# A change to a kernel

A Trainium2 kernel in raw Bass. Each change is traced through the code before it is run; then its result is given, and at the end why.

## The inputs

From the reference program:

~~~python
kernel_name = 'mk_vit_tower_d1_tok_img2048_r4_cd74d9'
~~~

The reference program's inputs, by name, type and shape:

~~~text
x: float32 [16, 256, 64, 2]
L0_tok_log_dt: float32 [256]
L0_tok_B_ri: float32 [256, 64, 2]
L0_tok_inv_A_real: float32 [256, 64]
L0_tok_A_imag: float32 [256, 64]
L0_attn_w_qkv: float32 [512, 1536]
L0_attn_b_qkv: float32 [1536]
L0_attn_pool_q: float32 [4, 512]
L0_attn_w_lm_qkv: float32 [512, 1536]
L0_attn_b_lm_qkv: float32 [1536]
L0_attn_w_lm_out: float32 [512, 512]
L0_attn_b_lm_out: float32 [512]
L0_attn_w_l2t_q: float32 [512, 512]
L0_attn_b_l2t_q: float32 [512]
L0_attn_w_l2t_out: float32 [512, 512]
L0_attn_b_l2t_out: float32 [512]
L0_attn_w_lm_kv: float32 [512, 1024]
L0_attn_b_lm_kv: float32 [1024]
L0_attn_w_out: float32 [512, 512]
L0_attn_b_out: float32 [512]
L0_attn_w_gate: float32 [512, 32]
L0_attn_b_gate: float32 [32]
L0_ffn_w_gate: float32 [2048, 512]
L0_ffn_w_up: float32 [2048, 512]
L0_ffn_w_down: float32 [512, 2048]
~~~

## The kernel

This version passes the check below. Parts that the changes do not touch are left out, as marked.

~~~python
import math
from contextlib import ExitStack, contextmanager
import concourse.bass as bass
import numpy as np
from concourse import mybir
ALU = mybir.AluOpType
ACT = mybir.ActivationFunctionType
AX = mybir.AxisListType
F32 = mybir.dt.float32
BF16 = mybir.dt.bfloat16
FP8 = mybir.dt.float8e4
U32 = mybir.dt.uint32
P = 128
BATCH = 16
# ... lines 15 to 17 left out
H = 32
# ... lines 19 to 24 left out
I = 2048
KC = D // P
# ... lines 27 to 69 left out
    def __init__(self, eng, sem, per=0, turn=None):
        self.eng, self.sem, self.per, self.turn, self.n = eng, sem, per, turn, 0
# ... lines 72 to 81 left out
class PerTile:
    def __init__(self, sem, per=1):
        self.sem, self.per = sem, per
    def credit(self, eng):
        eng.sem_inc(self.sem, 2 * self.per)
    def upto(self, t, j=None):
        return t * self.per + (2 * self.per + (self.per if j is None else j))
    def done(self, t, back):
        return t * self.per + (3 - back) * self.per
def tokenizer(nc, A, consts_d, h_d):
# ... lines 92 to 94 left out
    with ctx:
        def sb(name, shape, dt=F32):
            return ctx.enter_context(nc.sbuf_tensor(name, shape, dt))
        def sem(name):
            return nc.alloc_semaphore(name)
# ... lines 100 to 168 left out
        def _(act):
# ... lines 170 to 177 left out
            for ri in range(2):
                for a in range(2):
                    src = xin[:, a].rearrange("p c (n r) -> p c n r", r=2)[:, :, :, ri]
                    for e in range(2):
                        ins = act.activation(xdup[:, ri, a, :, e * NST:(e + 1) * NST], src, ACT.Copy)
                    ins.then_inc(s_xd, 1)
            for k in range(16):
                ri, q, a = k // 8, k % 4, (k % 8) // 4
                act.wait_ge(s_xtr, k + 1)
                act.activation(X[:, ri, a * P:(a + 1) * P, 4 * q:4 * q + 4],
                               ps[(k + 2) % 8][:].rearrange("p (q t) -> p t q", q=4), ACT.Copy).then_inc(s_ev, 1)
# ... lines 189 to 196 left out
            def phases(ch):
                if ch >= 2:
                    act.wait_ge(nf_ready, ch - 1)
                for t in range(CH):
                    ins = act.activation(ph[:, ch % 2, t], c("iota_a"), ACT.Copy,
                                         scale=par[:, 1, ch * CH + t:ch * CH + t + 1])
                ins.then_inc(ph_ready, 1)
            def tokens(ch):
# ... lines 205 to 207 left out
                for k in range(2):
                    ins = act.activation(hs[:, ch % 2, 8 * k:8 * k + 8], ps[ch % 2 * 2 + k][:].rearrange(
                        "p (t a) -> p t a", t=8), ACT.Copy)
# ... lines 211 to 224 left out
        def _(dve):
# ... lines 226 to 237 left out
            st.mark(dve.tensor_scalar(mz, zr, -1.0, 1.0, ALU.mult, ALU.add))
            st.mark(dve.tensor_scalar(pz, zr, 1.0, None, ALU.add))
# ... lines 240 to 243 left out
            st.mark(dve.tensor_tensor(dd, dd, zz, ALU.add))
            st.mark(dve.tensor_tensor(nn, nn, zz, ALU.add))
# ... lines 246 to 267 left out
            st(dve.tensor_tensor(gim, gim, t2, ALU.add))
# ... lines 269 to 276 left out
            for sel, turn in ((s1, 0.25), (s2, 0.5)):
                st(dve.tensor_scalar(t1, u, -2.0, turn, ALU.mult, ALU.add))
                st(dve.tensor_tensor(t1, t1, sel, ALU.mult))
                st(dve.tensor_tensor(u, u, t1, ALU.add))
            st(dve.tensor_scalar(t1, zi, 0.0, None, ALU.is_lt))
            st(dve.tensor_scalar(t1, t1, -2.0, 1.0, ALU.mult, ALU.add))
# ... lines 283 to 295 left out
            st(dve.tensor_scalar(c64[:, 2], par[:, 1], 64.0, ROUND, ALU.mult, ALU.add))
# ... lines 297 to 300 left out
            for w in range(2):
                st(dve.tensor_scalar(W[:, w], WB, c("off_w")[:, w:w + 1], ROUND, ALU.add, ALU.add))
# ... lines 303 to 318 left out
            st(dve.tensor_tensor(Pb[:, 0], Pb[:, 0], WA, ALU.add))
# ... lines 320 to 322 left out
            def fractions(ch):
# ... lines 324 to 326 left out
                st(dve.tensor_scalar(nf[:, ch % 2], ph[:, ch % 2], c("off_r"), ROUND, ALU.add, ALU.add))
# ... lines 328 to 330 left out
            for ch in range(NCH):
# ... lines 332 to 340 left out
                dve.tensor_tensor(L[:, u, 0], L[:, u, 0], L[:, u, 1], ALU.add).then_inc(l_ready, 1)
# ... lines 342 to 380 left out
class PoolAttention:
    def __init__(self, nc, ctx, name):
        def sb(n, shape, dt=F32):
            return ctx.enter_context(nc.sbuf_tensor(f"{name}_{n}", shape, dt))
        def count(n, per=1):
            return PerTile(nc.alloc_semaphore(f"{name}_{n}"), per)
# ... lines 387 to 392 left out
        self.zeroed = nc.alloc_semaphore(f"{name}_zeroed")
        self.scores = count("scores")
        self.max = count("max")
        self.exp = count("exp")
        self.prob = count("prob")
        self.ptp = count("ptp")
        self.ptc = count("ptc")
        self.sums = count("sums")
        self.read = count("read")
        self.lm = count("lm")
    def credits(self, pe, act, dve):
        for eng, counts in ((pe, (self.scores, self.ptp, self.sums)), (act, (self.exp, self.ptc)),
                            (dve, (self.max, self.prob, self.read, self.lm))):
            if eng is not None:
                for q in counts:
                    q.credit(eng)
# ... lines 409 to 426 left out
    def scalar_copy(self, act, t, bank):
        act.wait_ge(self.ptp.sem, self.ptp.upto(t))
        act.wait_ge(self.sums.sem, self.sums.done(t, 1))
        for b in range(2):
            ins = act.activation(self.pT[b * S:(b + 1) * S, b], bank[b * S:(b + 1) * S, P:2 * P], ACT.Copy)
# ... lines 432 to 438 left out
    def vector_pick(self, dve, t, bank, headm, out):
        dve.wait_ge(self.sums.sem, self.sums.upto(t))
        dve.wait_ge(self.lm.sem, self.lm.done(t, 1))
# ... lines 442 to 445 left out
        for b in range(2):
            ins = dve.tensor_reduce(out(b), self.lmx[:, :, b].rearrange("p c h m -> p c m h"), AX.X, ALU.add)
        ins.then_inc(self.lm.sem, 1)
def attention_local(nc, A, K, h_s, q_s, k_s, v_s, o_s):
    ctx = ExitStack()
    with ctx:
        def sb(name, shape, dt=F32):
            return ctx.enter_context(nc.sbuf_tensor("al_" + name, shape, dt))
        def sem(name):
            return nc.alloc_semaphore("al_" + name)
        def count(name, per=1):
            return PerTile(sem(name), per)
# ... lines 458 to 503 left out
        hx_in = [count(f"hx_in{u}", 16) for u in range(2)]
        st_r, xn_r, xt_p, xT_r, vg_a, vg_b, vs_r, v_r, tg_r = (count(n) for n in (
            "stc", "xnc", "xtp", "xTc", "vga", "vgb", "vsc", "vc", "tgc"))
        k_p, q_p, kr_r, qr_r, ks_r, qs_r = (count(n) for n in ("kp", "qp", "ropek", "ropeq", "ksum", "qsum"))
        qT_p, qT_r, kT_p, kT_r, kbd_r, pv_p, o_r = (count(n) for n in (
            "qTp", "qTc", "kTp", "kTc", "kbdc", "pvp", "oc"))
        s_p = count("sp", 4)
        mx_r = count("mxc")
        sub_r = count("sub", 2)
        exp_r = count("exp", 4)
        pt_p = count("ptp", 4)
        pt_a = count("pta", 4)
        bk_r, bq_r, bv_r = (count(n) for n in ("bias_k", "bias_q", "bias_v"))
        s_bits = sem("bits")
        v_out, qk_out, o_out = ([count(f"{n}_out{T}", per) for T in range(2)] for n, per in (
            ("v", 16), ("qk", 32), ("o", 16)))
        s_d = sem("s_d")
        s_dset = sem("s_dset")
        s_tick = sem("s_tick")
        wq_in, wx_r, wv_r, we_r = count("wq_in", 48), count("wx"), count("wv"), count("we")
        wq_r, wt_p, wt_r = count("wq", 3), count("wtp", 3), count("wtr", 3)
# ... lines 525 to 531 left out
        def weight_targets(n):
            return (K.wgT[:, :, bass.ds(n * P, P)], K.wuT[:, :, bass.ds(n * P, P)],
                    K.wdT[:, bass.ds((n // 4) * KC, KC), bass.ds((n % 4) * P, P)])
# ... lines 535 to 540 left out
        def _(sp):
            for q in (*hx_in, *v_out, *qk_out, *o_out):
                q.credit(sp)
# ... lines 544 to 562 left out
            wq_in.credit(sp)
            def weights(n):
                sp.wait_ge(wv_r.sem, wv_r.done(n, 1))
# ... lines 566 to 572 left out
            def element(i, last=False):
                for T in range(2):
                    t = i * 2 + T
                    row = lambda x: x[bass.ds(t, 1)].rearrange("a p d -> (a p) d")
                    sp.wait_ge(v_r.sem, v_r.upto(t))
                    sp.dma_start(row(v_s), v[:, T]).then_inc(v_out[T].sem, 16)
                    sp.wait_ge(kT_r.sem, kT_r.upto(t))
                    sp.dma_start(row(k_s), kT[:, T].rearrange("p c t -> p (c t)")).then_inc(qk_out[T].sem, 16)
                    sp.wait_ge(qT_r.sem, qT_r.upto(t))
                    sp.dma_start(row(q_s), qT[:, T].rearrange("p c t -> p (c t)")).then_inc(qk_out[T].sem, 16)
                    if last:
                        pass
                    elif T == 0:
                        weights(i + 1)
                    else:
                        for U in range(2):
                            sp.wait_ge(xn_r.sem, xn_r.upto(i * 2 + 4 + U))
                            tokens(i + 3, U)
                    sp.wait_ge(o_r.sem, o_r.upto(t))
                    sp.dma_start(row(o_s), o[:, T]).then_inc(o_out[T].sem, 16)
            with sp.Fori(0, BATCH - 1) as i:
                element(i)
            element(BATCH - 1, True)
# ... lines 596 to 601 left out
        def _(pool):
            pool.memset(vbd[:], 0.0).then_inc(s_pset, 1)
            pool.memset(att.pT[:], 0.0).then_inc(att.zeroed, 1)
            ks_r.credit(pool)
            qs_r.credit(pool)
            def rope_sums(t):
                for part, ready, free, out in ((1, kr_r, kT_p, ks_r), (0, qr_r, qT_p, qs_r)):
                    pool.wait_ge(ready.sem, ready.upto(t))
                    pool.wait_ge(free.sem, free.done(t, 1))
                    heads = slice(part * H, (part + 1) * H)
                    pool.tensor_tensor(qk[:, part * D:(part + 1) * D].rearrange("p (h d) -> p h d", d=DH), r1[:, heads],
                                       r2[:, heads], ALU.add).then_inc(out.sem, 1)
# ... lines 614 to 619 left out
            def rounded(n, units, ls):
                pool.wait_ge(we_r.sem, we_r.upto(n))
                for u in units:
                    ls(pool.tensor_tensor(qv[:, u], qv[:, u], qe[:, u], ALU.add))
# ... lines 624 to 627 left out
            wv_r.credit(pool)
            wq_r.credit(pool)
            scaled(0)
            rope_sums(0)
            def element(i, last=False):
                ls = Steps(pool, s_pw, 6, i)
                for T in range(2):
                    pool.wait_ge(s_p.sem, s_p.upto(i * 2 + T))
                    rounded(i, (range(2), range(2, 3))[T], ls)
                    if last and T == 1:
                        continue
                    rope_sums(i * 2 + T + 1)
                    if T == 1:
                        scaled(i + 1)
                ls.end()
            with pool.Fori(0, BATCH - 1) as i:
                element(i)
            element(BATCH - 1, True)
        @block.scalar
        def _(act):
            for q in (xn_r, xT_r, vs_r, v_r, tg_r, qT_r, kT_r, kbd_r, exp_r, pt_a, wt_r, bk_r, bq_r, bv_r):
                q.credit(act)
# ... lines 650 to 652 left out
            def turned(t, T):
                act.wait_ge(xt_p.sem, xt_p.upto(t))
                act.activation(xT[:, T].rearrange("p c t -> p (c t)"), ps[:, 6], ACT.Copy).then_inc(xT_r.sem, 1)
            def normalised(t, T):
                act.wait_ge(xt_p.sem, xt_p.done(t, 2))
                act.activation(xn[:, T], hx[:, T], ACT.Identity, bias=nmr[:, T:T + 1], scale=y1[:, T:T + 1]
                               ).then_inc(xn_r.sem, 1)
            def values(t, i, T):
                act.wait_ge(vg_a.sem, vg_a.upto(t))
                act.wait_ge(v_out[T].sem, v_out[T].done(i, 1))
                act.activation(v[:, T, 0:half], ps[:, 2, 0:half], ACT.Copy)
                act.wait_ge(qr_r.sem, qr_r.done(t, 1))
                act.activation(tg[:], ps[:, 2, half:half + H], ACT.Tanh, scale=0.5).then_inc(tg_r.sem, 1)
                act.wait_ge(vg_b.sem, vg_b.upto(t))
                act.activation(v[:, T, half:], ps[:, 3, 0:half], ACT.Copy).then_inc(vs_r.sem, 1)
            def paired_values(t, T):
                act.wait_ge(vs_r.sem, vs_r.upto(t))
                vx = v[:, T].rearrange("p (c g r d) -> p g c r d", c=KC, g=4, r=2)
                for b in range(2):
                    for r in range(2):
                        ins = act.activation(vbd[r * S:(r + 1) * S, T, b, :, :, r, 0:DH],
                                             vx[b * S:(b + 1) * S, :, :, r], ACT.Copy)
                ins.then_inc(v_r.sem, 1)
            def weights_out(i, u, bank):
                act.wait_ge(wt_p.sem, wt_p.upto(i, u + 1))
                act.activation(weight_targets(i)[u], (ps[:, bank] if u == 1 else half_bank(bank)).rearrange(
                    "p (k r) -> p k r", k=KC), ACT.Copy
                               ).then_inc(wt_r.sem, 1)
            def key_bias():
                act.activation(ps[:, 5], bias_rows[:, D:2 * D], ACT.Copy).then_inc(bk_r.sem, 1)
            def query_bias():
                act.activation(ps[:, 4], bias_rows[:, 0:D], ACT.Copy).then_inc(bq_r.sem, 1)
            def value_bias():
                act.activation(ps[:, 2, 0:half + H], bias_rows[:, 2 * D:gate0 + H], ACT.Copy)
                act.activation(ps[:, 3, 0:half], bias_rows[:, gate0 + H:], ACT.Copy).then_inc(bv_r.sem, 1)
            act.wait_ge(s_bits, 1)
# ... lines 689 to 703 left out
            def element(i, last=False):
                for T in range(2):
# ... lines 706 to 708 left out
                    act.wait_ge(qk_out[T].sem, qk_out[T].done(i, 1))
                    act.activation(kT[:, T].rearrange("p c t -> p (c t)"), ps[:, 5], ACT.Copy).then_inc(kT_r.sem, 1)
                    act.wait_ge(s_p.sem, s_p.done(t, 1))
                    for r in range(2):
                        ins = act.activation(kbd[:, :, :, r].rearrange("p c b s -> p (c b) s"),
                                             ps[:, 5].rearrange("p (c s) -> p c s", s=S), ACT.Copy,
# ... lines 715 to 717 left out
                    act.activation(qT[:, T].rearrange("p c t -> p (c t)"), ps[:, 4], ACT.Copy).then_inc(qT_r.sem, 1)
# ... lines 719 to 743 left out
                    act.wait_ge(pt_p.sem, pt_p.done(t, 1))
# ... lines 745 to 750 left out
                    for g in range(4):
                        act.wait_ge(pt_p.sem, pt_p.upto(t, g + 1))
                        act.activation(pT[:, g], ps[:, g], ACT.Copy).then_inc(pt_a.sem, 1)
# ... lines 754 to 757 left out
            with act.Fori(0, BATCH - 1) as i:
                element(i)
            element(BATCH - 1, True)
        @block.vector
        def _(dve):
            st = Steps(dve, s_dset)
            st.mark(dve.tensor_copy(caus[:], c("causal")[:, None, :].to_broadcast([P, 8, S])))
            for q in (st_r, kr_r, qr_r, mx_r, sub_r, o_r):
                q.credit(dve)
            att.credits(None, None, dve)
            def statistics(n, ls):
                dve.wait_ge(xn_r.sem, xn_r.done(n * 2 + 1, 2))
# ... lines 770 to 778 left out
            def rope(t, T, part):
                proj, ready, free = ((q_p, qr_r, qs_r), (k_p, kr_r, ks_r))[part]
                dve.wait_ge(proj.sem, proj.upto(t))
                dve.wait_ge(free.sem, free.done(t, 1))
# ... lines 783 to 791 left out
            def gates(t, i, T):
                dve.wait_ge(tg_r.sem, tg_r.upto(t))
                dve.wait_ge(o_out[T].sem, o_out[T].done(i, 1))
                dve.tensor_scalar(omg[:, T], tg[:], -0.5, 0.5, ALU.mult, ALU.add)
                dve.tensor_scalar(o[:, T, D:], tg[:], 0.5, 0.5, ALU.mult, ALU.add)
            def exponents(n, ls):
                dve.wait_ge(wq_in.sem, wq_in.upto(n))
                dve.wait_ge(wq_r.sem, wq_r.done(n, 1))
# ... lines 800 to 809 left out
            wx_r.credit(dve)
            we_r.credit(dve)
# ... lines 812 to 827 left out
            def element(i, last=False):
                ls = Steps(dve, s_d, 32, i)
                for T in range(2):
# ... lines 831 to 841 left out
                    dve.wait_ge(pt_p.sem, pt_p.done(t, 1))
                    for g in range(2):
                        dve.tensor_tensor(p[:, g].rearrange("p (h s) -> p h s", s=S),
                                          ps[:, g].rearrange("p (h s) -> p h s", s=S),
                                          mx[:, 8 * g:8 * g + 8, None].to_broadcast([P, 8, S]), ALU.add
# ... lines 847 to 876 left out
            with dve.Fori(0, BATCH - 1) as i:
                element(i)
            element(BATCH - 1, True)
        @block.tensor
        def _(pe):
            for q in (xt_p, vg_a, vg_b, k_p, q_p, qT_p, kT_p, s_p, pt_p, pv_p, wt_p):
                q.credit(pe)
            att.credits(pe, None, None)
            pe.wait_ge(s_dset, 1)
            def turned_in(out, x, k):
                return pe.matmul(out, x, ident, start=(k == 0), stop=True, is_transpose=True, skip_group_check=True)
# ... lines 888 to 892 left out
            def project(out, T, cols):
                for k in range(KC):
                    ins = pe.matmul(out, xT[:, T, k], w[:, k, cols], start=False, stop=True, skip_group_check=True)
# ... lines 896 to 901 left out
            def weights(i, u, bank):
                pe.wait_ge(wq_r.sem, wq_r.upto(i, u + 1))
                for k in range(KC):
                    if u == 1:
                        ins = turned_in(ps[:, bank, k * P:(k + 1) * P], qu[:, k * P:(k + 1) * P], k)
                    else:
                        ins = pe.transpose(half_bank(bank)[:, k * P:(k + 1) * P], qq[u][:, k * P:(k + 1) * P],
                                           K.identb[:])
                ins.then_inc(wt_p.sem, 1)
            for bank in (2, 3, 5, 4):
                ins = pe.matmul(ps[:, bank], K.identb[:], caus[:].rearrange("p h s -> p (h s)"), start=True, stop=True)
            ins.then_inc(s_bits, 1)
# ... lines 914 to 924 left out
            def element(i, last=False):
                for T in range(2):
# ... lines 927 to 939 left out
                    pe.wait_ge(att.read.sem, att.read.done(t, 1))
# ... lines 941 to 947 left out
                    pe.wait_ge(o_r.sem, o_r.done(t, 1))
                    for g in range(4):
                        if g == 2 and more:
                            pe.wait_ge(vs_r.sem, vs_r.upto(t + 1))
                        pe.matmul(ps[:, g], K.identb[:], caus[:].rearrange("p h s -> p (h s)"),
                                  start=True, stop=False, skip_group_check=True)
                    pe.wait_ge(kbd_r.sem, kbd_r.upto(t))
                    for k in range(KC):
                        for b in range(2):
                            for g in range(4):
                                rows = slice(32 * g, 32 * g + 32)
                                ins = pe.matmul(ps[b * S:(b + 1) * S, g, k * P:(k + 1) * P],
                                                qT[rows, T, k, b * S:(b + 1) * S],
                                                kbd[rows, k, b].rearrange("p r s -> p (r s)"),
                                                start=False, stop=True, skip_group_check=True)
                    ins.then_inc(s_p.sem, 4)
                    pe.wait_ge(wt_r.sem, wt_r.upto(i, 1) if T else wt_r.done(i, 1))
# ... lines 965 to 993 left out
            with pe.Fori(0, BATCH - 1) as i:
                element(i)
            element(BATCH - 1, True)
def landmark_attention(nc, A, K, L):
    ctx = ExitStack()
    with ctx:
        def sb(name, shape, dt=F32):
            return ctx.enter_context(nc.sbuf_tensor("la_" + name, shape, dt))
        def sem(name):
            return nc.alloc_semaphore("la_" + name)
# ... lines 1004 to 1036 left out
        def _(act):
# ... lines 1038 to 1041 left out
            for n in range(4):
# ... lines 1043 to 1045 left out
                for g in (0, 2):
                    act.wait_ge(s_pt, 4 * n + g + 1)
                    act.activation(pT[:, n % 2, g], ps[:, 4 * (n % 2) + g], ACT.Copy).then_inc(s_pta, 1)
            for R in range(2):
                act.wait_ge(s_lot, R + 1)
                act.activation(loT[:, :, R * P:(R + 1) * P], ps[:, R].rearrange("p (c t) -> p c t", c=KC), ACT.Copy
                               ).then_inc(s_lotc, 1)
        @block.vector
        def _(dve):
# ... lines 1055 to 1065 left out
            for R in range(2):
                dve.wait_ge(s_v_p, R + 1)
                dve.tensor_tensor(v[:, R, :, 0:DH], ps[:, R].rearrange("p (h d) -> p h d", d=DH),
                                  bv[:].rearrange("p (h d) -> p h d", d=DH), ALU.add).then_inc(s_v, 1)
            for n in range(4):
                R, hf, u = n // 2, n % 2, n % 2
# ... lines 1072 to 1088 left out
                for g in range(4):
                    ins = dve.tensor_tensor(
                        lo[:, R].rearrange("p (c g r d) -> p g c r d", c=KC, g=4, r=2)[:, g, 2 * hf:2 * hf + 2],
# ... lines 1092 to 1094 left out
            for m in range(KC):
                dve.wait_ge(s_op, m + 1)
                dve.scalar_tensor_tensor(K.lmfT[:, m], ps[:, 4 + m, 0:ROWS], bo[:, m:m + 1], K.lmfT[:, m],
                                         ALU.add, ALU.add).then_inc(s_lm, 1)
            for m in range(KC):
                dve.wait_ge(s_qp, m + 1)
                dve.tensor_scalar(K.l2qT[:, :, m], ps[:, m, 0:ROWS].rearrange("p (i r) -> p i r", r=NL), bq[:, m:m + 1],
                                  SCALE, ALU.add, ALU.mult).then_inc(s_q, 1)
        @block.tensor
        def _(pe):
# ... lines 1105 to 1119 left out
            def scores(n):
                R, hf, u = n // 2, n % 2, n % 2
                if n >= 2:
                    pe.wait_ge(s_lo, n - 1)
                for g in range(4):
                    pe.matmul(ps[:, 4 * u + g], K.identb[:], mask[:].rearrange("p a k -> p (a k)"), start=True,
                              stop=False, skip_group_check=True)
                for j in range(2):
                    for g in range(4):
                        rows = slice(32 * g, 32 * g + 32)
                        cc = 2 * hf + j
                        ins = pe.matmul(ps[:, 4 * u + g, j * 256:(j + 1) * 256], qkT[rows, cc, R * P:(R + 1) * P],
                                        kbd[rows, cc, R].rearrange("p r k -> p (r k)"), start=False, stop=True,
                                        skip_group_check=True)
                ins.then_inc(s_s, 1)
            scores(0)
            for n in range(4):
                R, hf, u = n // 2, n % 2, n % 2
# ... lines 1138 to 1146 left out
                for g in range(4):
                    for k in range(4):
                        h = 8 * (2 * hf + k // 2) + 2 * g + k % 2
# ... lines 1150 to 1171 left out
def landmarks_from_tokens(nc, K, k_s, v_s):
    ctx = ExitStack()
    with ctx:
        def sb(name, shape, dt=F32):
            return ctx.enter_context(nc.sbuf_tensor("lt_" + name, shape, dt))
        def sem(name):
            return nc.alloc_semaphore("lt_" + name)
# ... lines 1179 to 1209 left out
        def _(act):
# ... lines 1211 to 1220 left out
            def copy(i):
# ... lines 1222 to 1225 left out
                for b in range(2):
                    ins = act.activation(pT[b * S:(b + 1) * S, u, :, b],
                                         trans_b(u)[b * S:(b + 1) * S, 0:2 * P].rearrange("p (t n) -> p t n", t=2),
                                         ACT.Copy)
# ... lines 1230 to 1236 left out
        def _(dve):
# ... lines 1238 to 1258 left out
            def pick(i):
# ... lines 1260 to 1268 left out
                dve.tensor_reduce(K.roT[:, :, i * NL:(i + 1) * NL],
                                  lmx[:].rearrange("p (c y) m h -> p c (y m) h", c=KC), AX.X, ALU.add
# ... lines 1271 to 1325 left out
def landmark_keys(nc, A, K, gv_s):
    ctx = ExitStack()
    with ctx:
        def sb(name, shape, dt=F32):
            return ctx.enter_context(nc.sbuf_tensor("lk_" + name, shape, dt))
        def sem(name):
            return nc.alloc_semaphore("lk_" + name)
# ... lines 1333 to 1350 left out
        def _(dve):
            dve.wait_ge(s_w, 80)
            for m in range(KC):
                dve.wait_ge(s_op, m + 1)
                dve.scalar_tensor_tensor(K.lmfT[:, m], ps[:, m, 0:ROWS], bo[:, m:m + 1], K.lmfT[:, m],
                                         ALU.add, ALU.add).then_inc(s_lm, 1)
            for m in range(KC):
                dve.wait_ge(s_kp, m + 1)
                dve.tensor_scalar(K.gkT[:, m], ps[:, 4 + m, 0:ROWS], bk[:, m:m + 1], SCALE, ALU.add, ALU.mult)
            for R in range(2):
                dve.wait_ge(s_vp, R + 1)
                dve.tensor_tensor(gv[:, R], ps[:, R], bv[:], ALU.add).then_inc(s_v, 1)
# ... lines 1363 to 1382 left out
def block_exponents(eng, st, x, ebits, inv, back, inv_offset, back_offset):
# ... lines 1384 to 1387 left out
    st.mark(eng.tensor_scalar(inv.bitcast(U32), ebits, -1.0, float((254 + inv_offset) << 23), ALU.mult, ALU.add))
    st(eng.tensor_scalar(back, ebits.bitcast(F32), 2.0 ** back_offset, None, ALU.mult))
RSQRT_SEED = 0x5F3759DF
def rsqrt_steps(dve, st, var, ve, y, t):
    st(dve.tensor_scalar(ve, var, EPS_LN, None, ALU.add))
    st(dve.tensor_scalar(t.bitcast(U32), ve.bitcast(U32), 1, None, ALU.logical_shift_right))
    st(dve.tensor_scalar(y.bitcast(U32), t.bitcast(U32), -1.0, float(RSQRT_SEED), ALU.mult, ALU.add))
    for _ in range(3):
        st(dve.tensor_tensor(t, y, y, ALU.mult))
        st(dve.scalar_tensor_tensor(t, t, -0.5, ve, ALU.mult, ALU.mult))
        st(dve.scalar_tensor_tensor(y, t, 1.5, y, ALU.add, ALU.mult))
def attention_global(nc, A, K, h_s, q_s, o_s, gv_s, h1_s):
    ctx = ExitStack()
    with ctx:
        def sb(name, shape, dt=F32):
            return ctx.enter_context(nc.sbuf_tensor("ag_" + name, shape, dt))
        def sem(name):
            return nc.alloc_semaphore("ag_" + name)
# ... lines 1406 to 1414 left out
        qT, gate, o, h = sb("qT", [P, 2, KC, P]), sb("gate", [P, 2, H]), sb("o", [P, 2, D]), sb("h", [P, 2, D])
        mx, sm, sg = sb("mx", [P, 2 * H]), sb("sm", [P, 2 * H]), sb("sg", [P, 2 * H])
        p, pT = sb("p", [P, 2, D]), sb("pT", [P, 2, KC, P])
        a, a2, aT = sb("a", [P, 2, D]), sb("a2", [P, 2, D]), sb("aT", [P, 2, KC, P])
        h1 = sb("h1", [P, 2, D])
# ... lines 1420 to 1427 left out
        s_w, s_wl, s_b3, s_set, s_d = (sem(n) for n in ("w_in", "wl", "b3s", "set", "d"))
        q_in, o_in, h_in, g_in, gv_in, h1_out = (sem(n) for n in ("q_in", "o_in", "h_in", "g_in", "gv_in", "h1_out"))
        gbk_r, gbd_r, s_p, sub_r, exp_r, sg_r, pt_p, pt_r, pv_p, a2_r, a_r, at_p, at_r = (sem(n) for n in (
# ... lines 1431 to 1440 left out
        def _(sp):
# ... lines 1442 to 1452 left out
            def gates(i):
                if i:
                    sp.wait_ge(sg_r, i)
                sp.dma_start(gate[:], rows_of(o_s, i)[:, :, D:]).then_inc(g_in, 16)
# ... lines 1457 to 1460 left out
            def residual(i):
                if i:
                    sp.wait_ge(h1_t, 2 * i)
                sp.dma_start(h[:], h_s[:, i].rearrange("(b p) d -> p b d", p=P)).then_inc(h_in, 16)
            def store(i):
                sp.wait_ge(h1_t, 2 * i + 2)
                sp.dma_start(rows_of(h1_s, i), h1[:]).then_inc(h1_out, 16)
# ... lines 1468 to 1471 left out
            residual(0)
# ... lines 1473 to 1475 left out
            for j in range(-3, BATCH):
# ... lines 1477 to 1480 left out
                if some(j):
                    store(j)
                if 0 < j + 1 < BATCH:
                    residual(j + 1)
# ... lines 1485 to 1489 left out
        def _(pool):
# ... lines 1491 to 1495 left out
            def gated_sum(i):
# ... lines 1497 to 1500 left out
                pool.tensor_tensor(a[:], a2[:], o[:], ALU.add).then_inc(a_r, 1)
# ... lines 1502 to 1507 left out
        def _(act):
            def keys(i):
                if i:
                    act.wait_ge(s_p, i)
                for n in range(8):
                    ins = act.activation(gkbd[:, :, n], K.gkT[:, :, i * NL:(i + 1) * NL], ACT.Copy,
                                         scale=c("headm")[:, n:n + 1])
                ins.then_inc(gbk_r, 1)
            def values(i):
# ... lines 1517 to 1520 left out
                for n in range(8):
                    ins = act.activation(gvbd[:, :, n], rows[:, :, n], ACT.Copy, scale=c("headm")[:, n:n + 1])
# ... lines 1523 to 1526 left out
            def probs(i):
# ... lines 1528 to 1530 left out
                act.activation(pT[:].rearrange("p b c t -> p b (c t)"), ps[:, 2:4], ACT.Copy).then_inc(pt_r, 1)
            def rows(i):
# ... lines 1533 to 1535 left out
                act.activation(aT[:].rearrange("p b c t -> p b (c t)"), ps[:, 4:6], ACT.Copy).then_inc(at_r, 1)
            def normalised(i):
# ... lines 1538 to 1540 left out
                for T in range(2):
                    ins = act.activation(xn[:, T], h1[:, T], ACT.Identity, bias=nmr[:, T:T + 1], scale=y[:, T:T + 1])
                ins.then_inc(xn_r, 1)
            def quantized(i):
                act.wait_ge(xt_p, i + 1)
                for T in range(2):
                    ins = act.activation(K.xqT[:, :, (i * 2 + T) * P:(i * 2 + T + 1) * P],
                                         psx[:, T * KC:(T + 1) * KC], ACT.Copy)
# ... lines 1549 to 1567 left out
        def _(dve):
# ... lines 1569 to 1576 left out
            ls = Steps(dve, s_d)
# ... lines 1578 to 1588 left out
            def sums(i):
                dve.wait_ge(exp_r, i + 1)
                ls(dve.tensor_reduce(sm[:], p[:].rearrange("p b (h l) -> p (b h) l", l=NL), AX.X, ALU.add))
# ... lines 1592 to 1596 left out
                dve.tensor_tensor(sg[:], sm[:], gate[:].rearrange("p b h -> p (b h)"), ALU.mult).then_inc(sg_r, 1)
            def gated(i):
                dve.wait_ge(sg_r, i + 1)
# ... lines 1600 to 1602 left out
                dve.tensor_tensor(a2[:].rearrange("p b (h d) -> p (b h) d", d=DH),
                                  ps[:, 4:6].rearrange("p b (h d) -> p (b h) d", d=DH),
                                  sg[:, :, None].to_broadcast([P, 2 * H, DH]), ALU.mult).then_inc(a2_r, 1)
            def residual(i, T):
                dve.wait_ge(op_p, 2 * i + T + 1)
                if T == 0:
                    dve.wait_ge(h_in, 16 * (i + 1))
                    if i:
                        dve.wait_ge(h1_out, 16 * i)
                        dve.wait_ge(xn_r, i)
                dve.tensor_tensor(h1[:, T], ps[:, op_bank[T]], h[:, T], ALU.add).then_inc(h1_t, 1)
                dve.wait_ge(h1_t, 2 * i + T + 1)
                ls.mark(dve.bn_stats(bn[:, T], h1[:, T]))
# ... lines 1616 to 1635 left out
            for j in range(-3, BATCH + 1):
# ... lines 1637 to 1640 left out
                if some(j):
                    residual(j, 0)
                if some(j - 1):
                    quantized(j - 1)
                if some(j):
                    residual(j, 1)
# ... lines 1647 to 1652 left out
        def _(pe):
# ... lines 1654 to 1666 left out
                for k in range(KC):
                    ins = pe.matmul(out, aT[:, T, k], w[:, k], start=False, stop=(k == KC - 1))
                ins.then_inc(op_p, 1)
            def turned(src, bank, out):
                for T in range(2):
                    for k in range(KC):
                        ins = pe.transpose(ps[:, bank + T, k * P:(k + 1) * P], src[:, T, k * P:(k + 1) * P], ident)
                ins.then_inc(out, 1)
            def rows(i):
                pe.wait_ge(a_r, i + 1)
                turned(a, 4, at_p)
            def probs(i):
                pe.wait_ge(exp_r, i + 1)
                if i:
                    pe.wait_ge(pt_r, i)
                if i > 1:
                    pe.wait_ge(h1_t, 2 * i - 2)
                turned(p, 2, pt_p)
            def scores(i):
                pe.wait_ge(q_in, 16 * (i + 1))
                pe.wait_ge(gbk_r, i + 1)
                if i:
                    pe.wait_ge(sub_r, i)
                for T in range(2):
                    pe.matmul(ps[:, T], K.identb[:], gmask[:, T].rearrange("p h l -> p (h l)"), start=True,
                              stop=False, skip_group_check=True)
                    for k in range(KC):
                        ins = pe.matmul(ps[:, T, k * P:(k + 1) * P], qT[:, T, k],
                                        gkbd[:, k].rearrange("p h l -> p (h l)"), start=False, stop=True,
                                        skip_group_check=True)
                ins.then_inc(s_p, 1)
            def quantized(i):
                pe.wait_ge(xq_r, i + 1)
                if i:
                    pe.wait_ge(xt_r, i)
                for T in range(2):
                    for k in range(KC):
                        ins = pe.transpose(psx[:, T * KC + k], xq[:, T, k * P:(k + 1) * P], K.identb[:])
                ins.then_inc(xt_p, 1)
            def sums(i):
                pe.wait_ge(pt_r, i + 1)
                pe.wait_ge(gbd_r, i + 1)
                if i:
                    pe.wait_ge(at_r, i)
                for T in range(2):
                    for k in range(KC):
                        ins = pe.matmul(ps[:, 4 + T, k * P:(k + 1) * P], pT[:, T, k],
                                        gvbd[:, k].rearrange("p h d -> p (h d)"), start=True, stop=True)
                ins.then_inc(pv_p, 1)
            for j in range(-3, BATCH + 1):
                if some(j):
                    project(j, 0)
                    project(j, 1)
                if some(j + 1):
                    rows(j + 1)
                if some(j + 2):
                    probs(j + 2)
                if some(j + 3):
                    scores(j + 3)
                if some(j - 1):
                    quantized(j - 1)
                if some(j + 2):
                    sums(j + 2)
def ffn(nc, K, h1_s, out):
    ctx = ExitStack()
    with ctx:
        def sb(name, shape, dt=F32):
            return ctx.enter_context(nc.sbuf_tensor("ff_" + name, shape, dt))
        def count(name, per=1):
            return PerTile(nc.alloc_semaphore("ff_" + name), per)
        W2 = 2 * D
        NB = W2 // QB
        sg, z, zv = sb("sg", [P, 2, W2]), sb("z", [P, 2, W2]), sb("zv", [P, W2])
        z8 = sb("z8", [P, 2, W2], FP8)
        zq = sb("zq", [P, 2, W2], BF16)
        eb, inv, back = sb("eb", [P, NB], U32), sb("inv", [P, NB]), sb("back", [P, 2, NB])
        zT = sb("zT", [P, 2, 2 * KC, P], BF16)
        h1, y = sb("h1", [P, 2, D]), sb("y", [P, 2, D])
        gate = ctx.enter_context(nc.psum_tensor("ff_gate", [P, 2, 512], F32))
        up = ctx.enter_context(nc.psum_tensor("ff_up", [P, 2, 512], F32))
# ... lines 1747 to 1756 stand in the diff
        @block.sync
        def _(sp):
# ... lines 1759 to 1765 stand in the diff
                sp.dma_start(out[bass.ds(i, 1), T * P:(T + 1) * P].rearrange("a p d -> (a p) d"), y[:, T]
                             ).then_inc(y_out[T].sem, 16)
            def turn(i, j):
                q, u = i * NU + j, j % 2
# ... lines 1770 to 1800 stand in the diff
            for i in range(BATCH):
                for j in range(NU):
                    q, u = i * NU + j, j % 2
                    pool.wait_ge(z8_r.sem, z8_r.upto(q))
                    pool.wait_ge(zt_in[u].sem, zt_in[u].done(i * 2 + j // 2, 1))
                    pool.sem_inc(s_tickp, 1)
                    pool.tensor_tensor(zq[:, u].rearrange("p (k s) -> p k s", s=QB),
                                       z8[:, u].rearrange("p (k s) -> p k s", s=QB),
                                       back[:, u, :, None].to_broadcast([P, NB, QB]), ALU.mult
# ... lines 1810 to 1822 stand in the diff
                dve.wait_ge(up_p.sem, up_p.upto(q))
                dve.wait_ge(sg_r.sem, sg_r.upto(q))
                dve.tensor_tensor(z[:, u], sg[:, u], up[:].rearrange("p b n -> p (b n)"), ALU.mult
                                  ).then_inc(z_r.sem, 1)
                dve.wait_ge(z_r.sem, z_r.upto(q))
                dve.wait_ge(zq_r.sem, zq_r.done(q, 2))
                block_exponents(dve, ls, b3_(z[:, u]), eb[:], inv[:], back[:, u], -4, 4)
                ls(dve.tensor_tensor(b3_(zv[:]), b3_(z[:, u]), inv[:, :, None].to_broadcast([P, NB, QB]),
                                     ALU.mult))
# ... lines 1832 to 1854 stand in the diff
                        ins = pe.matmul(bank[:, n], K.xqT[:, k, bass.ds(t * P, P)],
                                        wT[:, k, (2 * hf + n) * D:(2 * hf + n + 1) * D],
                                        start=(k == 0), stop=(k == KC - 1))
                ins.then_inc(done.sem, 1)
            def gates(q, t, hf):
                pe.wait_ge(sg_r.sem, sg_r.done(q, 1))
                project(gate, K.wgT, g_p, t, hf)
            def ups(q, t, hf):
                pe.wait_ge(z_r.sem, z_r.done(q, 1))
                project(up, K.wuT, up_p, t, hf)
            def down(i, j):
# ... lines 1866 to 1875 stand in the diff
                    q = i * NU + j
                    ahead = not last or j < NU - 2
                    t2, hf2 = i * 2 + (j + 2) // 2, j % 2
                    if ahead:
                        gates(q + 2, t2, hf2)
                        ups(q + 2, t2, hf2)
                    if j:
                        down(i, j - 1)
                    elif not first:
                        down(i - 1, NU - 1)
            for q in range(2):
                gates(q, 0, q)
                ups(q, 0, q)
            element(0, first=True)
            for i in range(1, BATCH - 1):
                element(i)
            element(BATCH - 1, last=True)
            down(BATCH - 1, NU - 1)
class Kept:
    def __init__(self, nc, ctx):
        self.cst = ctx.enter_context(nc.sbuf_tensor("cst", [P, NCONST], F32))
        self.identb = ctx.enter_context(nc.sbuf_tensor("identb", [P, P], BF16))
        self.eps = ctx.enter_context(nc.sbuf_tensor("eps", [P, 1], F32))
        self.lmfT = ctx.enter_context(nc.sbuf_tensor("lmfT", [P, KC, ROWS], F32))
        self.l2qT = ctx.enter_context(nc.sbuf_tensor("l2qT", [P, BATCH, KC, NL], F32))
        self.roT = ctx.enter_context(nc.sbuf_tensor("roT", [P, KC, ROWS], F32))
        self.gkT = ctx.enter_context(nc.sbuf_tensor("gkT", [P, KC, ROWS], F32))
        self.wgT = ctx.enter_context(nc.sbuf_tensor("wgT", [P, KC, I], BF16))
        self.wuT = ctx.enter_context(nc.sbuf_tensor("wuT", [P, KC, I], BF16))
        self.wdT = ctx.enter_context(nc.sbuf_tensor("wdT", [P, I // P, D], BF16))
        self.eps_ln = self.eps[:]
    def c(self, name):
        a, b = CAT[name]
        return self.cst[:, a:b]
def load_constants(nc, K, consts_d):
    with nc.semaphore("kc_in") as s_in, nc.semaphore("kc_set") as s_set, nc.Block() as block:
        @block.sync
        def _(sp):
            sp.dma_start(K.cst[:], consts_d).then_inc(s_in, 16)
        @block.vector
        def _(dve):
            dve.wait_ge(s_in, 16)
            dve.memset(K.eps[:], EPS_LN).then_inc(s_set, 1)
            dve.tensor_copy(K.identb[:], K.c("ident")).then_inc(s_set, 1)
@contextmanager
def phase(nc):
    before = nc.snapshot_sems()
    yield
    nc.clear_and_free_semaphores(nc.allocated_since(before))
    nc.all_engine_barrier()
def build(nc, A, consts_d, out):
    def scratch(name, shape, dt=F32):
        return nc.dram_tensor(name, shape, dt, kind="Internal").ap()
    NT = 2 * BATCH
    h_s = scratch("h_s", (TOK, BATCH, D))
    q_s, k_s, v_s = (scratch(n, (NT, P, D)) for n in ("q_s", "k_s", "v_s"))
    o_s = scratch("o_s", (NT, P, D + H))
    with ExitStack() as ctx:
        ctx.enter_context(nc.allow_non_contiguous_dma(reason="a few thousand scalars of parameters"))
        with phase(nc):
            tokenizer(nc, A, consts_d, h_s)
        K = Kept(nc, ctx)
        load_constants(nc, K, consts_d)
        with phase(nc):
            attention_local(nc, A, K, h_s, q_s, k_s, v_s, o_s)
        with phase(nc):
            landmark_attention(nc, A, K, None)
        with phase(nc):
            landmarks_from_tokens(nc, K, k_s, v_s)
        gv_s = scratch("gv_s", (ROWS, D))
        with phase(nc):
            landmark_keys(nc, A, K, gv_s)
        h1_s = scratch("h1_s", (NT, P, D))
        with nc.sbuf_tensor("xqT", [P, KC, NT * P], BF16) as K.xqT:
            with phase(nc):
                attention_global(nc, A, K, h_s, q_s, o_s, gv_s, h1_s)
            with phase(nc):
                ffn(nc, K, h1_s, out)
_INS = ['x', 'L0_tok_log_dt', 'L0_tok_B_ri', 'L0_tok_inv_A_real', 'L0_tok_A_imag', 'L0_attn_w_qkv',
        'L0_attn_b_qkv', 'L0_attn_pool_q', 'L0_attn_w_lm_qkv', 'L0_attn_b_lm_qkv', 'L0_attn_w_lm_out',
# ... lines 1956 to 1980 left out
~~~

## The check

Each version is built for the chip and then run in the instruction-level simulator with its race detector on. The run must end, and the outputs must be finite and agree with the reference within bounds. A version can fail by a data race, a semaphore race, a deadlock, NaN or inf, wrong values, a read of memory that it has not written, or a refusal by the build. The simulator fills memory that was never written with NaN and refuses most reads of bytes that still belong to an earlier tile. The race detector takes semaphore waits and drains, with what follows from them, as order. Queue order serves between TensorE's matmuls and transposes, except in the row-tile case below; on another engine it does not order a compute instruction's write after an earlier compute instruction's read, whatever the distance. It also counts as data races, when nothing orders them, two engines on one PSUM bank and 32-partition quadrant, reads included; two matmuls from different row tiles of one tiling mode into one bank and quadrant; and two Pool instructions in which different Q7 cores both read or both write the same 16 partitions, the cores being counted from each operand's start partition. A wait on an engine's compute instruction covers its earlier compute instructions. Most reads of SBUF or PSUM bytes last written under another tensor's name are refused, padding included.

## Change 1, to the kernel above

~~~diff
--- before.py
+++ after.py
@@ -1747,10 +1747,10 @@
         acc = ctx.enter_context(nc.psum_tensor("ff_acc", [P, 2, 512], F32))
         h1_in = [count(f"h1_in{T}", 16) for T in range(2)]
         y_out = [count(f"y_out{T}", 16) for T in range(2)]
-        g_p, up_p, sg_r, z_r, z8_r, zq_r, dn_p, y_r = (count(n) for n in (
-            "g", "u", "sg_r", "z_r", "z8r", "zqr", "dn", "yr"))
+        g_p, up_p, sg_r, z_r, z8_r, zq_r, dn_p, y_r, res_r = (count(n) for n in (
+            "g", "u", "sg_r", "z_r", "z8r", "zqr", "dn", "yr", "res"))
         zt_in = [count(f"zt_in{u}", 16) for u in range(2)]
-        s_d = nc.alloc_semaphore("ff_d")
+        s_d, s_bits = nc.alloc_semaphore("ff_d"), nc.alloc_semaphore("ff_bits")
         s_tick, s_tickp = (nc.alloc_semaphore(f"ff_tick{k}") for k in range(2))
         block = ctx.enter_context(nc.Block())
         NU = 4
@@ -1759,7 +1759,7 @@
             for q in (*h1_in, *y_out, *zt_in):
                 q.credit(sp)
             def residual(t, T):
-                sp.wait_ge(y_r.sem, y_r.done(t, 2))
+                sp.wait_ge(res_r.sem, res_r.done(t, 2))
                 sp.dma_start(h1[:, T], h1_s[bass.ds(t, 1)].rearrange("a p d -> (a p) d")).then_inc(h1_in[T].sem, 16)
             def store(i, T):
                 sp.wait_ge(y_r.sem, y_r.upto(i * 2 + T))
@@ -1770,31 +1770,55 @@
                 sp.wait_ge(zq_r.sem, zq_r.upto(q))
                 sp.wait_ge(dn_p.sem, dn_p.done(q, 2))
                 sp.dma_start_transpose(zT[:, u], zq[:, u]).then_inc(zt_in[u].sem, 16)
-            def element(i, first):
+            for T in range(2):
+                residual(T, T)
+            for i in range(BATCH):
                 turn(i, 0)
-                residual(i * 2, 0)
+                if i:
+                    store(i - 1, 1)
                 turn(i, 1)
-                if not first:
-                    store(i - 1, 1)
-                residual(i * 2 + 1, 1)
+                if i + 1 < BATCH:
+                    residual(i * 2 + 2, 0)
                 turn(i, 2)
+                if i + 1 < BATCH:
+                    residual(i * 2 + 3, 1)
                 turn(i, 3)
                 store(i, 0)
-            element(0, True)
-            for i in range(1, BATCH):
-                element(i, False)
             store(BATCH - 1, 1)
             for q in y_out:
                 sp.wait_ge(q.sem, q.upto(BATCH - 1))
         @block.scalar
         def _(act):
-            sg_r.credit(act)
+            for q in (sg_r, y_r, res_r):
+                q.credit(act)
+            act.wait_ge(s_bits, 1)
+            def silu(i, j):
+                q, u = i * NU + j, j % 2
+                act.wait_ge(g_p.sem, g_p.upto(q))
+                act.wait_ge(z_r.sem, z_r.done(q, 2))
+                act.activation(sg[:, u], gate[:].rearrange("p b n -> p (b n)"), ACT.Silu).then_inc(sg_r.sem, 1)
+            def residual(i, T):
+                act.wait_ge(h1_in[T].sem, h1_in[T].upto(i))
+                act.wait_ge(y_r.sem, y_r.done(i * 2 + T, 2))
+                act.activation(acc[:, T], h1[:, T], ACT.Copy).then_inc(res_r.sem, 1)
+            def result(i, T):
+                t = i * 2 + T
+                act.wait_ge(dn_p.sem, dn_p.upto(t * 2 + 1))
+                act.wait_ge(y_out[T].sem, y_out[T].done(i, 1))
+                act.activation(y[:, T], acc[:, T], ACT.Copy).then_inc(y_r.sem, 1)
+            for T in range(2):
+                residual(0, T)
             for i in range(BATCH):
                 for j in range(NU):
-                    q, u = i * NU + j, j % 2
-                    act.wait_ge(g_p.sem, g_p.upto(q))
-                    act.wait_ge(z_r.sem, z_r.done(q, 2))
-                    act.activation(sg[:, u], gate[:].rearrange("p b n -> p (b n)"), ACT.Silu).then_inc(sg_r.sem, 1)
+                    silu(i, j)
+                    if j == 1 and i:
+                        result(i - 1, 1)
+                        residual(i, 1)
+                    if j == 3:
+                        result(i, 0)
+                        if i + 1 < BATCH:
+                            residual(i + 1, 0)
+            result(BATCH - 1, 1)
         @block.gpsimd
         def _(pool):
             zq_r.credit(pool)
@@ -1810,13 +1834,8 @@
                                        ).then_inc(zq_r.sem, 1)
         @block.vector
         def _(dve):
-            for q in (z_r, z8_r, y_r):
+            for q in (z_r, z8_r):
                 q.credit(dve)
-            def result(t, i, T):
-                dve.wait_ge(dn_p.sem, dn_p.upto(t * 2 + 1))
-                dve.wait_ge(h1_in[T].sem, h1_in[T].upto(i))
-                dve.wait_ge(y_out[T].sem, y_out[T].done(i, 1))
-                dve.tensor_tensor(y[:, T], acc[:, T], h1[:, T], ALU.add).then_inc(y_r.sem, 1)
             def unit(i, j, ls):
                 q, u = i * NU + j, j % 2
                 b3_ = lambda x: x.rearrange("p (k s) -> p k s", s=QB)
@@ -1832,23 +1851,20 @@
                 dve.sem_inc(s_tick, 1)
                 dve.tensor_scalar(z8[:, u], zv[:], 7.5 / 64, -7.5 / 64, ALU.min, ALU.max, saturate=False
                                   ).then_inc(z8_r.sem, 1)
-            def element(i, first):
+            def element(i):
                 ls = Steps(dve, s_d, NU * 6, i)
                 for j in range(NU):
                     unit(i, j, ls)
-                    if j == 1 and not first:
-                        result(i * 2 - 1, i - 1, 1)
-                    if j == 3:
-                        result(i * 2, i, 0)
                 ls.end()
-            element(0, True)
-            for i in range(1, BATCH):
-                element(i, False)
-            result(BATCH * 2 - 1, BATCH - 1, 1)
+            for i in range(BATCH):
+                element(i)
         @block.tensor
         def _(pe):
             for q in (g_p, up_p, dn_p):
                 q.credit(pe)
+            for T in range(2):
+                ins = pe.matmul(acc[:, T], K.identb[:], K.wdT[:, 0], start=True, stop=True)
+            ins.then_inc(s_bits, 1)
             def project(bank, wT, done, t, hf):
                 for n in range(2):
                     for k in range(KC):
@@ -1866,10 +1882,10 @@
                 q, u, T, hf = i * NU + j, j % 2, j // 2, j % 2
                 pe.wait_ge(zt_in[u].sem, zt_in[u].upto(i * 2 + T))
                 if hf == 0:
-                    pe.wait_ge(y_r.sem, y_r.done(i * 2 + T, 2))
+                    pe.wait_ge(res_r.sem, res_r.upto(i * 2 + T))
                 for k in range(2 * KC):
                     ins = pe.matmul(acc[:, T], zT[:, u, k], K.wdT[:, 2 * KC * hf + k],
-                                    start=(hf == 0 and k == 0), stop=(hf == 1 and k == 2 * KC - 1))
+                                    start=False, stop=True, skip_group_check=True)
                 ins.then_inc(dn_p.sem, 1)
             def element(i, first=False, last=False):
                 for j in range(NU):
~~~

### Trace

1. Hunks in order.
 - Semaphores: `res_r` ("ff_res") and `s_bits` ("ff_bits") are added.
 - SP: `residual` now waits on `res_r`, not `y_r`. Two loads move to the front, and later ones load `i*2+2` and `i*2+3`.
 - ACT: credits `y_r` and `res_r`, waits on `s_bits`, copies `h1` into PSUM `acc[:, T]`, and later copies `acc[:, T]` to `y[:, T]`.
 - DVE: `result` and its three waits are removed.
 - PE: two `start=True` matmuls write the `acc` banks. `down` waits `res_r.upto` and uses `start=False` throughout.

2. Counter arithmetic. `credit` adds 2, `upto(t)` is t+3, and `done(t, back)` is t+3-back.
 - `res_r` is incremented by ACT for t=0, 1 (prologue), 2 (i=0, j=3), 3 (i=1, j=1), 4 (i=1, j=3), up to 31 (i=15, j=1). That is tile order.
 - `y_r` follows `result(0,0)` at i=0 j=3, `result(0,1)` at i=1 j=1, and ends with `result(15,1)`. That is also tile order.
 - Each counter has one incrementing engine, with its credit issued first, so no wait can be met by a mixture of engines.

3. Are the has_written bits right for the seed? The Trainium skill's PSUM page says ACT writes do not touch the bits, and a matmul without `first_mm` adds only where the bit is set.
 - `pe.matmul(acc[:, T], K.identb[:], K.wdT[:, 0], start=True, stop=True)` writes 128 partitions × 512 fp32, the whole bank, for T=0 and T=1. All bits in both banks become set.
 - Later `start=True` matmuls go to `gate` and `up`, which are separate two-bank tensors. Every later `acc` matmul has `start=False`, so nothing clears the bits.
 - The down sums therefore add onto `h1` for all 16 elements. All eight products of hf=0 and hf=1 go to the same `acc[:, T]`, giving h1 + down, as the removed DVE add gave.

4. Operands of the new instructions.
 - `identb` is [P,P] bf16 and `wdT[:, 0]` is [P,512] bf16. The identity is written by `load_constants`. `wdT` is written by `weights_out` in `attention_local`, where n=0..3 fill chunk 0's four column blocks. Barriers close both.
 - ACT writes fp32 to PSUM, which is legal, and reads fp32 PSUM into SBUF `y`. `ACT.Copy` exists in every table set, so it sits beside Silu.

5. Could ACT's first seed be overwritten by the priming matmul, or share its bank? `ins.then_inc(s_bits, 1)` is on the second matmul. PE completes in order, and `act.wait_ge(s_bits, 1)` stands before `residual(0, 0)`. Ordered.

6. PE against ACT on `acc[:, T]`, first trip.
 - `down(0,0)` waits `res_r.upto(0)`=3, the seed's completion. `down(0,1)` follows on PE.
 - `result(0,0)` waits `dn_p.upto(1)`=4, which is down q=1.
 - `residual(1,0)` waits `y_r.done(2,2)`=3, the completion of that read. `down(1,0)` waits `res_r.upto(2)`=5.
 - For T=1: `down(0,2)` waits `res_r.upto(1)`=4, and `result(0,1)` waits `dn_p.upto(3)`=6. `residual(1,1)` then waits `y_r.done(3,2)`=4, and `down(1,2)` waits 6.
 - While ACT holds bank T, PE may use the other bank only. A middle element, i=7, T=1, gives t=15: `result` waits `dn_p.upto(31)`=34, which is q=31, j=3. The chain repeats.

7. `h1` reuse. The SP load for t=2 waits `res_r.done(2,2)`=3, so ACT's read of tile 0 has completed. ACT's own `h1_in[0].upto(1)` is 64, reached from credit 32 plus two loads. The second load is issued only after ACT consumed the first, so two loads never share one count in flight.

8. `y` reuse. `result` for i waits `y_out[T].done(i, 1)`, the preceding store. `store(i, T)` waits `y_r.upto(i*2+T)`. The last stores are waited on by SP's closing loop.

9. Did DVE lose order it needed from the removed waits? In `unit`, the `z_r.upto(q)` wait covers all earlier DVE instructions, including the previous unit's `z8` read of `zv`. `zq_r.done(q,2)` covers Pool's reads of `z8` and `back`. Neither came from `dn_p`, `h1_in` or `y_out`. The removed instruction was not counted in `ls`, so `NU * 6` still stands. The body of `Steps` is left out.

10. Deadlock, first trips.
 - PE primes; `gates(0)` needs sg 2, which is credited before ACT's `s_bits` wait. SP loads t=0 and t=1 (waits 1 and 2, against credit 2), and ACT seeds both. `silu(0,0)` and `silu(0,1)` follow.
 - PE at j=2 does `gates(4)`, needing `silu` q=3, then `ups(4)` and `down(0,1)`. ACT does `silu` q=3 before `result(0,0)`, so `down(0,1)` is reachable.
 - `residual(1,0)` needs SP's load of t=2, placed after `turn(0,1)` and before `turn(0,2)`. `turn(0,1)` needs only zq q=1 and credit.
 - PE at j=3 does `gates(5)`, needing `silu` q=4, which follows `residual(1,0)`. No cycle.

11. Next trip and the end.
 - At i=1, j=1 ACT does `silu` q=5, then `result(0,1)`, needing `down(0,3)`. PE reaches that at i=1, j=0 after `gates(6)`, which needs only `silu` q=5. The transpose `turn(0,3)` precedes `store(0,0)` on SP.
 - `residual(1,1)` needs the load of t=3, issued after `turn(0,2)`, already passed. SP's `store(0,1)` precedes `turn(1,1)`. It needs `result(0,1)`, which does not need `turn(1,1)`.
 - For i=15 the loads are skipped by `i + 1 < BATCH`, and so is ACT's `residual(16,0)`. `down(15,3)` follows the last element, then `result(15,1)` and `store(15,1)`. Seeds and loads both total 32.

12. Transposes remain only on SP's queue, and plain loads beside them need nothing. PE's `zt_in` waits and SP's `dn_p.done(q,2)` are untouched, so `zT` is still guarded.

13. Numerics. The sum order changes to h1 first, in fp32 accumulation, a rounding-level difference. The seed is nonzero but valid because the bits are known set (step 3).

14. Weighing. No fault was followed to a failure. The riskiest new access is ACT's seed into `acc[:, T]` between PE groups. It is closed by `act.wait_ge(y_r.sem, y_r.done(i * 2 + T, 2))` before it, `res_r.upto(i * 2 + T)` after it, and the priming matmuls for the bits. The forecast is that the version passes.

Verdict before the run: it passes the check (chance of passing: 92 in 100).

### Result

The version passed the check.

## Why change 1 passed

A near version deadlocked:

~~~text
DeadlockException: Deadlock detected!
simulate(): machine quiescent with 41 timeline(s) still parked — deadlock:
  core 0 I-10332: parked on SemWait { wait: SyncWait { sync_type: semaphore, id: 108, ant_name: Some("ff_sg_r"), wait_mode: sem_ge_imm, wait_value: Some(3), wait_reg: None }, receive_overhead_ns: 29 }
  core 0 I-10351:
~~~

From that version to this one:

~~~diff
--- before.py
+++ after.py
@@ -1771,17 +1771,18 @@
                 sp.wait_ge(dn_p.sem, dn_p.done(q, 2))
                 sp.dma_start_transpose(zT[:, u], zq[:, u]).then_inc(zt_in[u].sem, 16)
-            def element(i, first):
+            for T in range(2):
+                residual(T, T)
+            for i in range(BATCH):
                 turn(i, 0)
-                residual(i * 2, 0)
+                if i:
+                    store(i - 1, 1)
                 turn(i, 1)
-                if not first:
-                    store(i - 1, 1)
-                residual(i * 2 + 1, 1)
+                if i + 1 < BATCH:
+                    residual(i * 2 + 2, 0)
                 turn(i, 2)
+                if i + 1 < BATCH:
+                    residual(i * 2 + 3, 1)
                 turn(i, 3)
                 store(i, 0)
-            element(0, True)
-            for i in range(1, BATCH):
-                element(i, False)
             store(BATCH - 1, 1)
             for q in y_out:
~~~

The weak place is the first trip. ACT now runs `residual(0, T)` for both T before any `silu`, and each call waits for its `h1` load at `h1_in[T].upto(0)`, 48 against a credit of 32. SP must therefore issue both loads before anything that depends on `silu`. The lines `for T in range(2): residual(T, T)` ahead of `turn(0, 0)` do that. Their own waits, `res_r.done` 1 and 2, are met by ACT's credit of 2.

In the near version SP began with `turn(i, 0)`, then `residual(i * 2, 0)`. `turn(0, 0)` waits for `zq_r.upto(0)`, which needs Pool, DVE's `z`, and so `silu(0, 0)`. ACT was parked before that on the load queued behind the turn. The circle closes: SP, ACT, DVE, Pool, SP. The message fits: `ff_sg_r` at 3 is the first `silu` increment above the credit of 2. Both DVE's `sg_r.upto(0)` and PE's `sg_r.done(1, 1)` have that value, so the parked engine is only likely one of these. The rule comes from the code: each queue waits in program order.

Later loads follow `turn(i, 1)` and `turn(i, 2)`. For t=2 the load's own wait needs only `res_r` 3, the first seed, and the turns ahead of it depend on `silu` q=0 and q=1, which precede `residual(1, 0)` on ACT, so it is issued without waiting for anything at or behind ACT's `residual(1, 0)`.

The trace in hindsight. The forecast was right. Step 10 decided it: SP loads both tiles first, ACT seeds, then `silu` runs. It did not say that placing them after `turn(0, 0)` would hang, yet its walk closes that risk.

Step 3 is false in "All eight products of hf=0 and hf=1": `range(2 * KC)` gives 8 matmuls per half, and the two halves use all 16 chunks of `wdT`, so 16 products reach each bank. The conclusion stands.

The semaphore values recounted in steps 6, 7, 8, 10 and 11 agree with the code. Step 9 left `Steps` open, and the result settles that. The run also settles, for the simulator, that the nonzero ACT seed adds correctly after the priming matmuls. A chip run: not run.

To carry over. When work that waits on a DMA load is moved to the front of one engine's queue, check that the issuing queue starts that load before any wait that depends on that engine's later instructions, on the first trip above all.
